# A change to a kernel

A Trainium2 kernel in raw Bass. Each change is traced through the code before it is run; then its result is given, and at the end why.

## The inputs

From the reference program:

~~~python
kernel_name = 'mk_flamingo_gated_d2_seqx_r8_8fa4c2'
~~~

The reference program's inputs, by name, type and shape:

~~~text
x: float32 [4, 256, 128]
ctx_1024: float32 [4, 1601, 128]
itok_BxSx64_0_2047: int32 [4, 256, 64]
g_xattn: float32 [2]
g_ffn: float32 [2]
L0_xattn_W_q: float32 [128, 128]
L0_xattn_W_kv_down: float32 [128, 128]
L0_xattn_W_kv_up: float32 [256, 128]
L0_xattn_W_out: float32 [128, 128]
L0_ffn_W1: float32 [128, 512]
L0_ffn_b1: float32 [512]
L0_ffn_quantum_phases: float32 [512]
L0_ffn_quantum_weights_real: float32 [512]
L0_ffn_quantum_weights_imag: float32 [512]
L0_ffn_W2: float32 [512, 128]
L0_ffn_b2: float32 [128]
L1_xattn_Wq: float32 [128, 1024]
L1_xattn_bq: float32 [1024]
L1_xattn_Wk: float32 [128, 1024]
L1_xattn_bk: float32 [1024]
L1_xattn_Wv: float32 [128, 1024]
L1_xattn_bv: float32 [1024]
L1_xattn_Wo: float32 [1024, 128]
L1_xattn_bo: float32 [128]
L1_xattn_ln_gamma: float32 [128]
L1_xattn_ln_beta: float32 [128]
L1_ffn_w_gate: int32 [384, 128]
L1_ffn_w_up: int32 [384, 128]
L1_ffn_w_down: int32 [128, 384]
~~~

## The kernel

This version passes the check below. Parts that the changes do not touch are left out, as marked.

~~~python
from contextlib import ExitStack
import numpy as np
import concourse.bass as bass
from concourse import mybir
F32 = mybir.dt.float32
F32R = mybir.dt.float32r
BF16 = mybir.dt.bfloat16
I32 = mybir.dt.int32
ALU = mybir.AluOpType
ACT = mybir.ActivationFunctionType
AX = mybir.AxisListType
P = 128
B, SQ, SKV = 4, 256, 1601
ROWS = B * SQ
NT = ROWS // P
QT = SQ // P
EPS = 1e-5
PI = float(np.pi)
# ... lines 19 to 30 left out
SPAD = SKV + 1
# ... lines 32 to 36 left out
PACK = 3 * P + 2
PACKO = P + 1
F0, FC0 = 512, 4
F1, FC1 = 384, 3
MAGIC = 1.5 * 2.0 ** 23
TWO_PI_HI = 6.28125
TWO_PI_LO = 2 * np.pi - 6.28125
PI_DOWN = 3.1415925
def program(nc, x, ctxT, ctx0, idx, gates, wqT, wdT, wuT, woT, w1, b1, theta, wre, wim, w2, b2,
            wqkv, wout, bo, gamma, beta, wgT, wupT, wdnT, out):
    with ExitStack() as stack:
        def sb(name, shape, dt=F32):
            return stack.enter_context(nc.sbuf_tensor(name, shape, dt))
        def sem(name):
            return stack.enter_context(nc.semaphore(name))
        early = ExitStack()
        def eb(name, shape, dt=F32):
            return early.enter_context(nc.sbuf_tensor(name, shape, dt))
        X = sb("X", [P, NT, P])
        XN = sb("XN", [P, NT, P])
        XNT = sb("XNT", [P, ROWS])
        stats = sb("stats", [P, NT, 6])
        mv = sb("mv", [P, NT, 2])
        std = sb("std", [P, NT])
        rstd = sb("rstd", [P, NT])
        ident = sb("ident", [P, P])
        identb = sb("identb", [P, P], BF16)
        gate = sb("gate", [P, 4])
        graw = sb("graw", [P, 4])
        flag = sb("flag", [1, 1], I32)
# ... lines 67 to 73 stand in the diff
        wf = sb("wf", [P, 2 * F1 + FC1 * P])
        Y = sb("Y", [P, NT, P])
        rowv = sb("rowv", [P, 3, P])
        w0 = eb("w0", [P, 5, P])
        C0 = eb("C0", [P, B, KEYS0])
        CKV = eb("CKV", [P, B * KEYS0])
        K0T = eb("K0T", [P, B * KEYS0])
        V0 = eb("V0", [P, B * KT0, P])
        Q0T = eb("Q0T", [P, ROWS])
        headmask = eb("headmask", [P, H0])
        QM = eb("QM", [P, 2, H0, P])
        iota_i = eb("iota_i", [P, KEYS0], I32)
        iota = eb("iota", [P, KEYS0], BF16)
        idxi = eb("idxi", [P, NT, PICK], I32)
        idxf = eb("idxf", [P, NT, PICK])
# ... lines 89 to 101 left out
        O0T = eb("O0T", [P, P])
        flags = eb("flags", [P, 4])
        flagrow = eb("flagrow", [1, P])
        away = eb("away", [P, NT, PICK])
        GC = eb("GC", [P, KEYS0])
        GCKV = eb("GCKV", [P, KEYS0])
        gidx = eb("gidx", [P, PICK])
        gbest = eb("gbest", [P, 2, H0])
        gneg = eb("gneg", [P, H0])
        gshrink = eb("gshrink", [P, 2, H0])
        gpart = eb("gpart", [P, H0])
# ... lines 113 to 131 stand in the diff
        negpart = sb("negpart", [P, 2 * QT, NC])
        negmax = sb("negmax", [P, 2 * QT])
        neghi = sb("neghi", [P, 2 * QT], F32R)
        negsplit = sb("negsplit", [P, 2 * QT, 2])
        sums = sb("sums", [P, SQ])
        recip = sb("recip", [P, SQ])
        ONR = sb("ONR", [P, SQ])
        ON = sb("ON", [P, SQ])
        PS = stack.enter_context(nc.psum_tensor("PS", [P, 8, 512], F32))
        s_x, s_idx, s_w0, s_ff, s_row, s_gate, s_wi = (sem(n) for n in (
            "x_loaded", "idx_loaded", "w0_loaded", "ffn_loaded", "rows_loaded", "gates_loaded",
            "int_weights_loaded"))
        s_const0, s_const = sem("const_cleared"), sem("const_ready")
        s_iota = sem("iota_ready")
        s_tanh = sem("gates_ready")
        s_ln, s_var, s_std, s_rstd, s_xn = (sem(n) for n in (
            "ln_stats", "var_ready", "std_ready", "rstd_ready", "xn_ready"))
        s_tp, s_xnt = sem("xn_transposed"), sem("xnt_stored")
        s_x0 = sem("x_updated")
        s_pro, s_proe = sem("prologue_matmuls"), sem("prologue_stored")
        s_idxf = sem("idx_float")
        s_oh, s_cnt, s_c1, s_log, s_nv, s_mask = (sem(n) for n in (
            "onehot_ready", "counts_ready", "count1_ready", "log_ready", "never_ready", "mask_ready"))
        s_qm = sem("masked_q_ready")
        s_s0, s_t0, s_nb, s_p0, s_pt, s_pts, s_o0, s_rec, s_on0, s_ot, s_ots, s_y0 = (
            sem(n) for n in ("l0_scores", "l0_max", "l0_negmax", "l0_probs", "l0_probsT",
                             "l0_probsT_stored", "l0_out", "l0_recip", "l0_normed", "l0_outT",
                             "l0_outT_stored", "l0_proj"))
        s_range, s_rrow, s_flag = sem("pick_range"), sem("pick_range_row"), sem("flag_ready")
        (g_xl, g_go, g_qm, g_ctx, g_ckv, g_ckvs, g_kv, g_kvs, g_oh, g_cnt, g_c1, g_nv, g_log,
         g_mask, g_s, g_t, g_best, g_shr, g_p, g_pt, g_pts, g_o, g_step, g_norm, g_ot,
         g_ots, g_y, g_x) = (sem("all_" + n) for n in (
            "x_loaded", "block_started", "masked_q", "context", "ckv", "ckv_stored", "kv", "kv_stored",
# ... lines 165 to 172 stand in the diff
        s_wf = sem("int_weights_float")
        s_g, s_gs, s_ht = sem("gate_up_ready"), sem("silu_ready"), sem("h_ready")
        s_ones = sem("l1_constants")
        s_ct = sem("context_loaded")
        s_wp = [sem(f"qkv_weights_loaded{u}") for u in range(2)]
        s_wo = [sem(f"out_weights_loaded{u}") for u in range(2)]
        (s_qp, s_qh, s_ql, s_kp, s_kh, s_kl, s_vp, s_vs, s_ms, s_mr, s_nm, s_nh, s_nl, s_nt, s_nq,
         s_sc, s_pr, s_ph, s_pl, s_pv, s_pvl, s_vl, s_rc, s_nr, s_bv, s_po, s_ya) = (sem(n) for n in (
            "q_projected", "q_high", "q_low", "k_projected", "k_high", "k_low", "v_projected",
            "v_stored", "max_scores", "max_reduced", "negmax_ready", "negmax_high", "negmax_split",
# ... lines 183 to 185 left out
        s_dup = [[sem(f"k_high_twice{u}{half}") for half in range(2)] for u in range(2)]
        s_su = sem("sums_copied")
        s_yi, s_yl, s_yg = sem("y_started"), sem("y_scaled"), sem("y_normed")
        s_out = sem("out_stored")
# ... lines 190 to 193 left out
        def all_blocks(engine, before, tile_start, block, tile_end, after=lambda: None):
# ... lines 195 to 206 left out
        ALLP = AT[:, :, :].rearrange("p f n -> p (f n)").rearrange("p (h k) -> p h k", k=KEYS0)
        def ln_vector(v, k, src, dst):
            for t in range(NT):
                v.bn_stats(stats[:, t, :], src[:, t, :]).then_inc(s_ln, 1)
            v.wait_ge(s_ln, 2 * NT * k + NT)
            for t in range(NT):
                v.bn_aggr(mv[:, t, :], stats[:, t, :]).then_inc(s_ln, 1)
            v.wait_ge(s_ln, 2 * NT * (k + 1))
            v.tensor_scalar(std[:, :], mv[:, :, 1], EPS, None, ALU.add).then_inc(s_var, 1)
# ... lines 216 to 218 left out
            for t in range(NT):
                v.tensor_scalar(dst[:, t, :], src[:, t, :], mv[:, t, 0:1], rstd[:, t:t + 1],
                                ALU.subtract, ALU.mult).then_inc(s_xn, 1)
# ... lines 222 to 224 left out
        def transpose_tensor(pe, k, ln):
            pe.wait_ge(s_xn, NT * (ln + 1))
# ... lines 227 to 239 left out
        def _(sp):
# ... lines 241 to 249 left out
            sp.dma_start(W2[:, :, :], w2.rearrange("(c p) d -> p c d", p=P)).then_inc(s_ff, 16)
            for n, src in enumerate((b1, theta, wre, wim)):
                sp.dma_start(fcol[:, n, :], src).then_inc(s_ff, 16)
# ... lines 253 to 255 left out
            sp.dma_start(wi[:, 0:F1], wgT).then_inc(s_wi, 16)
            sp.dma_start(wi[:, F1:2 * F1], wupT).then_inc(s_wi, 16)
            sp.dma_start(wi[:, 2 * F1:], wdnT).then_inc(s_wi, 16)
            def reload():
                sp.wait_ge(s_x0, NT)
                sp.dma_start(X[:, :, :], x.rearrange("(t p) d -> p t d", p=P)).then_inc(g_xl, 16)
            def load_block(b, t, j, n):
                sp.wait_ge(g_go, n + 1)
                sp.dma_start(GC[:, :], ctx0[b, :, bass.ds(j * KEYS0, KEYS0)]).then_inc(g_ctx, 16)
            all_blocks(sp, reload, nothing, load_block, nothing)
# ... lines 266 to 272 stand in the diff
                sp.dma_start(WP[:, u, :], wqkv[g]).then_inc(s_wp[u], 16)
            def load_out(g, u):
                sp.dma_start(WO[:, u, :], wout[g]).then_inc(s_wo[u], 16)
            def duplicate(s, u):
                for half, (k0, k1) in enumerate(((0, CHUNK[2][0]), (CHUNK[2][0], SPAD))):
                    sp.wait_ge(s_kh, NC * s + 2 * half + 2)
                    for h in range(2):
                        sp.dma_start(KA[HD1:P, u, h, k0:k1].bitcast(F32),
                                     KA[0:HD1, u, h, k0:k1].bitcast(F32)).then_inc(s_dup[u][half], 16)
                    if half == 0:
                        sp.dma_start(QB[0:HD1, u, :, :].bitcast(F32),
                                     QA[0:HD1, u, :, :].bitcast(F32)).then_inc(s_dup[u][half], 16)
            def feed(s, g, u, last=False):
                duplicate(s, u)
                if not last:
                    if not (isinstance(s, int) and s == 0):
                        sp.wait_ge(s_vl, VG * s)
                        sp.wait_ge(s_kl, NC * s)
                        sp.wait_ge(s_ql, s)
                        met()
                    load_pair(g + 1, 1 - u)
                if not (isinstance(s, int) and s < 2):
# ... lines 295 to 303 stand in the diff
                    sp.wait_ge(s_vp, VG * s0)
                    sp.wait_ge(s_qp, s0)
                    load_batch(b)
                    sp.wait_ge(s_vl, VG * s0 - VG)
                    sp.wait_ge(s_kl, NC * s0 - NC)
                    load_pair(0, 0)
                feed(s0, 0, 0)
                feed(s0 + 1, 1, 1)
                with sp.Fori(1, PAIRS // 2 - 1) as j:
                    for u in range(2):
# ... lines 314 to 316 left out
            sp.wait_ge(s_x0, NT * 4)
# ... lines 318 to 320 left out
        def _(pool):
# ... lines 322 to 339 left out
            pool.wait_ge(s_proe, 8)
            def masked_q(t, u):
                q = Q0T[:, bass.ds(t * P, P)]
                pool.tensor_tensor(QM[:, u, :, :],
                                   q.rearrange("p (o n) -> p o n", o=1).to_broadcast([P, H0, P]),
                                   headmask[:, :].rearrange("p (h o) -> p h o", o=1)
                                   .to_broadcast([P, H0, P]), ALU.mult).then_inc(s_qm, 1)
            masked_q(0, 0)
            masked_q(1, 1)
            with pool.Fori(1, NT // 2) as j:
# ... lines 350 to 356 stand in the diff
            pool.wait_ge(s_ones, 2)
            pool.memset(VH[:, :, :, :, HD1:].bitcast(F32), 1.0).then_inc(s_ones, 1)
            pool.wait_ge(s_ones, 3)
            pool.memset(VL[:, :, :, :, HD1:].bitcast(F32), 0.0).then_inc(s_ones, 1)
            pool.wait_ge(s_ones, 4)
            pool.memset(KB[HD1:HD1 + 2, :, :, :].bitcast(F32), 1.0).then_inc(s_ones, 1)
            def low_part(i, u, kt):
                n = NK * i + kt
                pool.wait_ge(s_pr, n + 1)
                if not (isinstance(n, int) and n < 2):
# ... lines 367 to 369 left out
                pool.tensor_tensor(PL[0:m, c, :], PR[0:m, c, :], PH[0:m, c, :].bitcast(F32),
                                   ALU.subtract).then_inc(s_pl, 1)
# ... lines 372 to 380 left out
        def _(pe):
# ... lines 382 to 432 left out
            def out0(t, b, hp):
                pe.wait_ge(s_pts, 8 * t + hp + 1)
                half = hp // 4
                if hp % 4 == 0 and not (isinstance(t, int) and t + half == 0):
                    pe.wait_ge(s_on0, 2 * t + half)
# ... lines 438 to 445 left out
            def tail0(t):
                pe.wait_ge(s_on0, 2 * t + 2)
                if not (isinstance(t, int) and t == 0):
                    pe.wait_ge(s_x0, t)
# ... lines 450 to 471 left out
            with pe.Fori(0, NT // 2 - 1) as j:
                attend0(2 * j + 1, j, 1, True)
                attend0(2 * j + 2, j + 1, 0, True)
            attend0(NT - 1, B - 1, 1, False)
# ... lines 476 to 513 left out
                                             P0T[:, 0, r, kt, :], V0[:, kt, :],
                                             start=(kt == 0), stop=(kt == KT0 - 1))
                    last.then_inc(g_o, 1)
            def project(t):
                pe.wait_ge(g_norm, t + 1)
                pe.transpose(PS[:, 7, 0:P], O0[:, :, :].rearrange("p h e -> p (h e)"), ident[:, :])\
                    .then_inc(g_ot, 1)
                pe.wait_ge(g_ots, t + 1)
                pe.matmul(PS[:, 7, P:2 * P], O0T[:, :], w0[:, 4, :], start=True, stop=True)\
                    .then_inc(g_y, 1)
            all_blocks(pe, nothing, nothing, block, project)
# ... lines 525 to 544 stand in the diff
                def later(i):
                    return not (isinstance(i, int) and i <= 0)
                def q():
                    pe.wait_ge(s_wp[u], 16 * (s // 2 + 1) if isinstance(s, int) else
                               8 * (s - u) + 16)
                    if later(s):
                        pe.wait_ge(s_vl, VG * s - 1)
                    pe.matmul(PS[:, PJ[0], 0:SQ], WP[:, u, 0:P], XB[:, :], start=True, stop=True)\
                        .then_inc(s_qp, 1)
                def k(c):
                    def go():
# ... lines 556 to 564 left out
                        pe.matmul(PS[:, PJ[1 - c % 2], 0:n], WP[:, u, P:2 * P], CT[:, k0:k0 + n],
                                  start=True, stop=True).then_inc(s_kp, 1)
                    return go
                def v(g):
                    def go():
# ... lines 570 to 576 left out
                        for kt in range(4 * g, min(4 * g + 4, NK)):
                            m = TK if kt < NK - 1 else LASTK
                            last = pe.matmul(PS[0:m, PJ[g % 2], (kt % 4) * P:(kt % 4 + 1) * P],
                                             CT[:, kt * TK:kt * TK + m], WP[:, u, 2 * P:3 * P],
# ... lines 581 to 583 left out
                def m(n):
                    def go():
# ... lines 586 to 597 left out
                        pe.matmul(PS[:, MAXB[n % 2], 0:cols], QA[:, u, h, qt * P:(qt + 1) * P],
                                  KA[:, u, h, k0:k0 + cols], start=True, stop=True).then_inc(s_ms, 1)
# ... lines 600 to 607 left out
            def scores(i, u, kt):
# ... lines 609 to 616 left out
                for h in range(2):
                    o = PS[0:m, bank, h * SQ:(h + 1) * SQ]
                    pe.matmul(o, KA[:, u, h, kt * TK:kt * TK + m], QA[:, u, h, :], start=True, stop=False)
# ... lines 620 to 622 left out
            def values_high(i, u, kt, h):
# ... lines 624 to 630 left out
                o = PS[:, OB[u], h * SQ:(h + 1) * SQ]
                p = PH[0:m, (u + kt) % 2, h * SQ:(h + 1) * SQ]
                pe.matmul(o, VH[0:m, u, kt, h, :], p, start=(kt == 0 and h == 0), stop=False,
                          skip_group_check=True)
                last = pe.matmul(o, VL[0:m, u, kt, h, :], p, start=False, stop=False,
                                 skip_group_check=True)
                if h:
                    last.then_inc(s_pv, 1)
            def values_low(i, u, kt):
                pe.wait_ge(s_pl, NK * i + kt + 1)
                m = TK if kt < NK - 1 else LASTK
                for h in range(2):
                    last = pe.matmul(PS[:, OB[u], h * SQ:(h + 1) * SQ], VH[0:m, u, kt, h, :],
                                     PL[0:m, (u + kt) % 2, h * SQ:(h + 1) * SQ], start=False,
                                     stop=(kt == NK - 1), skip_group_check=True)
                last.then_inc(s_pvl, 1)
            def project_pair(i, u):
# ... lines 648 to 654 left out
                for qt in range(QT):
                    last = pe.matmul(PS[:, PJ[1], qt * P:(qt + 1) * P], ON[:, qt * P:(qt + 1) * P],
                                     WO[:, u, 0:P], start=True, stop=True)
                last.then_inc(s_po, 1)
            def step(i, u, first=False, last=False):
                after = {(n, place): [] for n in range(NK) for place in range(3)}
                if not last:
# ... lines 662 to 667 left out
                    for n, at in enumerate(MAXAT):
                        after[at].append(m(n))
                    after[NK - 2, 2].append(rows)
                    after[NK - 1, 2].append(lambda: scores(i + 1, 1 - u, 0))
                if not first:
                    after[6, 0].insert(0, lambda: project_pair(i - 1, 1 - u))
                for kt in range(NK):
                    if kt + 1 < NK:
                        scores(i, u, kt + 1)
                    for piece in after[kt, 0]:
                        piece()
                    values_high(i, u, kt, 0)
                    for piece in after[kt, 1]:
                        piece()
                    values_high(i, u, kt, 1)
                    if kt:
                        values_low(i, u, kt - 1)
                    for piece in after[kt, 2]:
                        piece()
                values_low(i, u, NK - 1)
            pe.wait_ge(s_ones, 5)
            q, k, v, m, rows = side(0, 0)
            q()
            for c in range(NC):
                k(c)()
            for g in range(VG):
                v(g)()
            for n in range(16):
                m(n)()
            rows()
            scores(0, 0, 0)
            step(0, 0, first=True)
            with pe.Fori(0, IT // 2 - 1) as j:
                step(2 * j + 1, 1)
                step(2 * j + 2, 0)
            step(IT - 1, 1, last=True)
            project_pair(IT - 1, 1)
# ... lines 705 to 710 stand in the diff
                    pe.wait_ge(s_ht, n - 1)
                pe.matmul(PS[:, n % 2, :], wf[:, c * P:(c + 1) * P], XNT[:, 512 * half:512 * half + 512],
# ... lines 713 to 727 stand in the diff
            a.activation(gate[:, :], graw[:, :], ACT.Tanh).then_inc(s_tanh, 1)
            ln_scalar(a, 0)
            transpose_scalar(a, 0)
            for n, (dst, bank) in enumerate(((CKV, 0), (CKV, 1), (K0T, 2), (K0T, 3), (V0, 4), (V0, 5),
                                             (Q0T, 0), (Q0T, 1))):
                a.wait_ge(s_pro, n + 1)
                flat = dst[:, :, :].rearrange("p t n -> p (t n)") if dst is V0 else dst[:, :]
                a.activation(flat[:, 512 * (n % 2):512 * (n % 2) + 512], PS[:, bank, :], ACT.Copy)\
                    .then_inc(s_proe, 1)
            def log_counts(t):
                a.wait_ge(s_c1, t + 1)
                a.activation(logc[:, :], count1[:, :], ACT.Ln).then_inc(s_log, 1)
            def exps0(t, u, hp):
# ... lines 741 to 746 left out
                for r in range(2):
                    h = 2 * hp + r
                    last = a.activation(P0[:, hp % 2, r, :], T0[:, hp % 2, r, :], ACT.Exp,
                                        bias=nb0[:, h:h + 1], accum_out=sum0[:, u, h:h + 1])
# ... lines 751 to 770 left out
            with a.Fori(0, NT // 2 - 1) as j:
                attend0(2 * j + 1, 1, True)
                attend0(2 * j + 2, 0, True)
            attend0(NT - 1, 1, False)
            def block(b, t, j, n):
# ... lines 776 to 785 left out
                for h in range(H0):
                    last = a.activation(ALLP[:, h, :], ALLP[:, h, :], ACT.Exp, bias=gneg[:, h:h + 1],
# ... lines 788 to 790 left out
                    a.wait_ge(g_pt, 8 * n + hp + 1)
                    if hp:
                        a.wait_ge(g_o, 8 * n + hp)
                    a.activation(P0T[:, 0, :, :, :].rearrange("p r k n -> p (r k n)"), PS[:, 1, :],
                                 ACT.Copy).then_inc(g_pts, 1)
            def turned(t):
                a.wait_ge(g_ot, t + 1)
                a.activation(O0T[:, :], PS[:, 7, 0:P], ACT.Copy).then_inc(g_ots, 1)
            all_blocks(a, nothing, nothing, block, turned)
            ln_scalar(a, 1)
# ... lines 801 to 819 stand in the diff
            def side(s, u):
                def q():
                    a.wait_ge(s_qp, s + 1)
                    for h in range(2):
                        last = a.activation(QA[0:HD1, u, h, :], PS[HD1 * h:HD1 * h + HD1, 6, 0:SQ],
                                            ACT.Identity,
                                            bias=WP[HD1 * h:HD1 * h + HD1, u, 3 * P:3 * P + 1])
                    last.then_inc(s_qh, 1)
                def k(c):
                    def go():
                        a.wait_ge(s_kp, NC * s + c + 1)
                        k0, n = CHUNK[c]
                        for h in range(2):
                            last = a.activation(KA[0:HD1, u, h, k0:k0 + n],
                                                PS[HD1 * h:HD1 * h + HD1, 7 - c % 2, 0:n],
                                                ACT.Identity,
                                                bias=WP[HD1 * h:HD1 * h + HD1, u, 3 * P + 1:3 * P + 2])
# ... lines 837 to 849 left out
            def exps(i, u, kt):
# ... lines 851 to 857 left out
                a.activation(PH[0:m, c, :], PS[0:m, 2 + c, :], ACT.Exp, scale=SCALE1).then_inc(s_ph, 1)
                a.activation(PR[0:m, c, :], PS[0:m, 2 + c, :], ACT.Exp, scale=SCALE1).then_inc(s_pr, 1)
            def add_bv(i, u):
# ... lines 861 to 864 left out
                a.activation(ON[:, :], ONR[:, :], ACT.Identity, bias=WO[:, u, P:P + 1])\
                    .then_inc(s_bv, 1)
            def step(i, u, first=False, last=False):
# ... lines 868 to 875 left out
                if not first:
                    pieces[5].append(lambda: add_bv(i - 1, 1 - u))
# ... lines 878 to 887 left out
            step(0, 0, first=True)
            with a.Fori(0, IT // 2 - 1) as j:
                step(2 * j + 1, 1)
                step(2 * j + 2, 0)
            step(IT - 1, 1, last=True)
# ... lines 893 to 896 left out
            for n in range(2 * FC1):
                a.wait_ge(s_g, n + 1)
                if n >= 2:
                    a.wait_ge(s_ht, n - 1)
                a.activation(ff[:, n % 2, 0, :], PS[:, n % 2, :], ACT.Silu).then_inc(s_gs, 1)
        @block.vector
        def _(v):
# ... lines 904 to 913 left out
            v.tensor_scalar(flags[:, 3:4], flags[:, 1:2], -1.0, KEYS0 - 1.0, ALU.mult, ALU.add)\
# ... lines 915 to 926 left out
            def count_mask(t, u):
# ... lines 928 to 931 left out
                v.tensor_scalar(never[:, :], PS[:, 6, 0:KEYS0], 0.5, NEVER, ALU.is_lt, ALU.mult)\
# ... lines 933 to 935 left out
                v.scalar_tensor_tensor(mask[:, u, :], logc[:, :], 1.0 / SCALE0, never[:, :],
                                       ALU.mult, ALU.add).then_inc(s_mask, 1)
            def max0(t, u, hp, more):
# ... lines 939 to 946 left out
                for r in range(2):
                    last = v.tensor_tensor_reduce(T0[:, hp % 2, r, :],
                                                  PS[:, hp % 2, r * KEYS0:(r + 1) * KEYS0],
                                                  mask[:, u, :], SCALE0, -3e38, ALU.add, ALU.max,
# ... lines 951 to 953 left out
                v.tensor_scalar(nb0[:, 2 * hp:2 * hp + 2], mx0[:, 2 * hp:2 * hp + 2], -1.0, None,
                                ALU.mult).then_inc(s_nb, 1)
            def norm0(t, u, half):
                v.wait_ge(s_p0, 8 * t + 4 * half + 4)
                v.reciprocal(rec0[:, 8 * half:8 * half + 8], sum0[:, u, 8 * half:8 * half + 8])\
                    .then_inc(s_rec, 1)
                v.wait_ge(s_rec, 2 * t + half + 1)
                v.wait_ge(s_o0, 8 * t + 4 * half + 4)
                if half == 0 and not (isinstance(t, int) and t == 0):
                    v.wait_ge(s_ot, t)
                own = PS[:, 4:6, :].rearrange("p b n -> p (b n)")
                own = bass.AP(own.tensor, own.offset + 64 * half, [own.ap[0], [P + HD0, 8], [1, HD0]])
                v.tensor_tensor(O0[:, 8 * half:8 * half + 8, :], own,
                                rec0[:, 8 * half:8 * half + 8].rearrange("p (h o) -> p h o", o=1)
                                .to_broadcast([P, 8, HD0]), ALU.mult).then_inc(s_on0, 1)
            def add0(t):
                v.wait_ge(s_y0, t + 1)
                xt = X[:, bass.ds(t, 1), :].rearrange("p o n -> p (o n)")
                v.scalar_tensor_tensor(xt, PS[:, 7, P:2 * P], gate[:, 0:1], xt, ALU.mult, ALU.add)\
                    .then_inc(s_x0, 1)
# ... lines 974 to 994 left out
            with v.Fori(0, NT // 2 - 1) as j:
                attend0(2 * j + 1, 1, True)
                attend0(2 * j + 2, 0, True)
            attend0(NT - 1, 1, False)
# ... lines 999 to 1004 left out
            def true_picks():
                done(v.tensor_scalar(away[:, :, :], idxf[:, :, :], 0.0, float(SKV), ALU.is_lt,
                                     ALU.mult), 5)
                done(v.tensor_tensor(idxf[:, :, :], idxf[:, :, :], away[:, :, :], ALU.add), 6)
# ... lines 1009 to 1011 left out
            def tile_start(t):
                v.tensor_tensor(QM[:, 0, :, :],
# ... lines 1014 to 1016 left out
                                .to_broadcast([P, H0, P]), ALU.mult).then_inc(g_qm, 1)
                v.tensor_scalar(gbest[:, 1, :], mx0[:, :], 0.0, -3e38, ALU.mult, ALU.add)
                v.memset(gsum[:, :], 0.0).then_inc(g_step, 1)
                v.memset(gacc[:, :, :], 0.0).then_inc(g_step, 1)
                v.tensor_scalar(gidx[:, :], idxf[:, bass.ds(t, 1), :].rearrange("p o k -> p (o k)"),
                                float(KEYS0), None, ALU.add).then_inc(g_step, 1)
            def block(b, t, j, n):
                base = t * PER_TILE + SO_FAR + TILE_STEPS + j * BLOCK_STEPS
                v.wait_ge(g_step, base)
                v.tensor_scalar(gidx[:, :], gidx[:, :], float(KEYS0), None, ALU.subtract)\
# ... lines 1027 to 1034 left out
                v.tensor_scalar(never[:, :], PS[:, 6, 0:KEYS0], 0.5, NEVER, ALU.is_lt, ALU.mult)\
# ... lines 1036 to 1038 left out
                v.scalar_tensor_tensor(mask[:, 0, :], logc[:, :], 1.0 / SCALE0, never[:, :],
                                       ALU.mult, ALU.add).then_inc(g_mask, 1)
                v.wait_ge(g_mask, n + 1)
                for hp in range(8):
                    v.wait_ge(g_s, 8 * n + hp + 1)
                    v.tensor_tensor(ALLP[:, 2 * hp:2 * hp + 2, :],
                                    PS[:, 0, :].rearrange("p (r k) -> p r k", k=KEYS0),
                                    mask[:, 0:1, :].to_broadcast([P, 2, KEYS0]), ALU.add)\
                        .then_inc(g_t, 1)
                v.wait_ge(g_t, 8 * n + 8)
                done(v.tensor_scalar(ALLP[:, :, :], ALLP[:, :, :], SCALE0, None, ALU.mult), base + 1)
                done(v.tensor_reduce(mx0[:, :], ALLP[:, :, :], AX.X, ALU.max), base + 2)
                done(v.tensor_tensor(gbest[:, 0, :], mx0[:, :], gbest[:, 1, :], ALU.max), base + 3)
                v.tensor_scalar(gneg[:, :], gbest[:, 0, :], -1.0, None, ALU.mult).then_inc(g_step, 1)
                done(v.tensor_tensor(gshrink[:, 0, :], gbest[:, 1, :], gbest[:, 0, :], ALU.subtract),
# ... lines 1054 to 1059 left out
                for half in range(2):
                    own = PS[:, 2 + 2 * half:4 + 2 * half, :].rearrange("p b n -> p (b n)")
                    own = bass.AP(own.tensor, own.offset + 64 * half,
                                  [own.ap[0], [P + HD0, 8], [1, HD0]])
                    last = v.tensor_copy(gown[:, 8 * half:8 * half + 8, :], own)
                last.then_inc(g_step, 1)
                done(v.tensor_tensor(gacc[:, :, :], gacc[:, :, :],
                                     gshrink[:, 1, :].rearrange("p (h o) -> p h o", o=1)
                                     .to_broadcast([P, H0, HD0]), ALU.mult), base + 7)
                v.tensor_tensor(gacc[:, :, :], gacc[:, :, :], gown[:, :, :], ALU.add)\
                    .then_inc(g_step, 1)
                done(v.tensor_tensor(gsum[:, :], gsum[:, :], gshrink[:, 1, :], ALU.mult), base + 9)
                v.tensor_tensor(gsum[:, :], gsum[:, :], gpart[:, :], ALU.add).then_inc(g_step, 1)
            def tile_end(t):
                base = t * PER_TILE + SO_FAR + PER_TILE
                v.wait_ge(g_step, base - 1)
                done(v.reciprocal(rec0[:, :], gsum[:, :]), base)
                v.tensor_tensor(O0[:, :, :], gacc[:, :, :],
                                rec0[:, :].rearrange("p (h o) -> p h o", o=1)
                                .to_broadcast([P, H0, HD0]), ALU.mult).then_inc(g_norm, 1)
                v.wait_ge(g_y, t + 1)
                xt = X[:, bass.ds(t, 1), :].rearrange("p o n -> p (o n)")
                v.scalar_tensor_tensor(xt, PS[:, 7, P:2 * P], gate[:, 0:1], xt, ALU.mult, ALU.add)\
                    .then_inc(g_x, 1)
            v.wait_ge(s_x0, NT)
# ... lines 1085 to 1096 stand in the diff
                chain(v.scalar_tensor_tensor(dst, tmp, -TWO_PI_HI, src, ALU.mult, ALU.add))
                chain(v.scalar_tensor_tensor(dst, tmp, -TWO_PI_LO, dst, ALU.mult, ALU.add))
            reduce_angle(trig[:, 1, :], fcol[:, 1, :], trig[:, 0, :])
            chain(v.tensor_scalar(trig[:, 3, :], trig[:, 1, :], PI / 2, None, ALU.add))
            chain(v.tensor_scalar(trig[:, 0, :], trig[:, 3, :], PI, -2 * PI, ALU.is_gt, ALU.mult))
            chain(v.tensor_tensor(trig[:, 3, :], trig[:, 3, :], trig[:, 0, :], ALU.add))
            v.tensor_scalar(trig[:, 3, :], trig[:, 3, :], PI_DOWN, -PI_DOWN, ALU.min, ALU.max)\
# ... lines 1104 to 1143 stand in the diff
                if bias:
                    v.tensor_tensor(yb[:, n, :, :], y, B2[:, :].rearrange("p (o d) -> p o d", o=1)
                                    .to_broadcast([P, 4, P]), ALU.add).then_inc(s_yb, 1)
                    v.wait_ge(s_yb, n + 1)
                    y = yb[:, n, :, :]
                xs = X[:, 4 * (n % 2):4 * (n % 2) + 4, :]
                v.scalar_tensor_tensor(xs, y, gate[:, g:g + 1], xs, ALU.mult, ALU.add)\
                    .then_inc(s_x0, 4)
            for n in range(2):
                add_ffn(n, 2, True, 2)
            v.wait_ge(s_x0, 2 * NT)
            ln_vector(v, 2, X, XN)
            v.wait_ge(s_row, 16 * 3)
# ... lines 1157 to 1164 stand in the diff
                def q():
                    v.wait_ge(s_qh, s + 1)
                    for h in range(2):
                        last = v.scalar_tensor_tensor(
                            QA[HD1:P, u, h, :], PS[HD1 * h:HD1 * h + HD1, 6, 0:SQ],
                            WP[HD1 * h:HD1 * h + HD1, u, 3 * P:3 * P + 1],
                            QA[0:HD1, u, h, :].bitcast(F32), ALU.add, ALU.subtract)
                    last.then_inc(s_ql, 1)
                def k(c):
                    def go():
                        v.wait_ge(s_kh, NC * s + c + 1)
                        k0, n = CHUNK[c]
                        for h in range(2):
                            last = v.scalar_tensor_tensor(
                                KB[0:HD1, u, h, k0:k0 + n], PS[HD1 * h:HD1 * h + HD1, 7 - c % 2, 0:n],
                                WP[HD1 * h:HD1 * h + HD1, u, 3 * P + 1:3 * P + 2],
                                KA[0:HD1, u, h, k0:k0 + n].bitcast(F32), ALU.add, ALU.subtract)
                        last.then_inc(s_kl, 1)
                    return go
                def low(g):
                    def go():
# ... lines 1186 to 1188 left out
                        v.tensor_tensor(VL[0:n, u, k0:k1, :, 0:HD1],
                                        PS[0:n, 6 + g % 2, 0:(k1 - k0) * P]
                                        .rearrange("p (k h d) -> p k h d", h=2, d=HD1),
                                        VH[0:n, u, k0:k1, :, 0:HD1].bitcast(F32), ALU.subtract)\
# ... lines 1193 to 1204 left out
                def split():
# ... lines 1206 to 1214 left out
                    v.tensor_tensor(negsplit[:, :, 1], negmax[:, :], neghi[:, :].bitcast(F32),
                                    ALU.subtract).then_inc(s_nl, 1)
                def store():
                    v.wait_ge(s_nt, s + 1)
                    for h in range(2):
                        last = v.tensor_copy(QB[HD1:HD1 + 2, u, h, :], PS[0:2, 0, h * SQ:(h + 1) * SQ])
                    last.then_inc(s_nq, 1)
                return q, k, low, m, split, store
            def copy_sums(i, u):
# ... lines 1224 to 1226 left out
                for h in range(2):
                    last = v.tensor_copy(sums[HD1 * (1 - h):HD1 * (2 - h), :],
                                         PS[HD1:P, 4 + u, h * SQ:(h + 1) * SQ])
# ... lines 1230 to 1235 left out
            def normalise(i, u):
# ... lines 1237 to 1239 left out
                for h in range(2):
                    last = v.tensor_tensor(ONR[HD1 * h:HD1 * h + HD1, :],
                                           PS[0:HD1, 4 + u, h * SQ:(h + 1) * SQ],
                                           recip[HD1 * (1 - h):HD1 * (2 - h), :], ALU.mult)
                last.then_inc(s_nr, 1)
            def add_pair(i, b):
# ... lines 1246 to 1249 left out
                v.tensor_tensor(y, y, PS[:, 7, 0:QT * P], ALU.add).then_inc(s_ya, 1)
            def step(i, u, b_prev, first=False, last=False):
                pieces = {n: [] for n in range(NK + 1)}
                if not last:
# ... lines 1254 to 1257 left out
                    for n, (kt, place) in enumerate(MAXAT):
                        pieces[kt].append(m(n))
                    for g in range(VG):
                        pieces[9 + g].append(low(g))
# ... lines 1262 to 1281 left out
            step(0, 0, 0, first=True)
            with v.Fori(0, B - 1) as b:
                with v.Fori(0, PAIRS // 2) as j:
                    step(PAIRS * b + 2 * j + 1, 1, b)
                    step(PAIRS * b + 2 * j + 2, 0, b)
            with v.Fori(0, PAIRS // 2 - 1) as j:
                step(PAIRS * (B - 1) + 2 * j + 1, 1, B - 1)
                step(PAIRS * (B - 1) + 2 * j + 2, 0, B - 1)
            step(IT - 1, 1, B - 1, last=True)
# ... lines 1291 to 1296 left out
            v.wait_ge(s_xn, 4 * NT)
            v.tensor_tensor(Y[:, :, :], Y[:, :, :], rowv[:, 1:2, :].to_broadcast([P, NT, P]),
                            ALU.mult).then_inc(s_yl, 1)
            v.wait_ge(s_yl, 1)
            v.tensor_tensor(Y[:, :, :], Y[:, :, :], rowv[:, 2:3, :].to_broadcast([P, NT, P]),
                            ALU.add).then_inc(s_yg, 1)
            v.wait_ge(s_yg, 1)
            v.scalar_tensor_tensor(X[:, :, :], Y[:, :, :], gate[:, 1:2], X[:, :, :],
                                   ALU.mult, ALU.add).then_inc(s_x0, NT)
            v.wait_ge(s_x0, 3 * NT)
            ln_vector(v, 4, X, XN)
            for n in range(2 * FC1):
                v.wait_ge(s_gs, n + 1)
                v.tensor_tensor(AT[:, n // 2, 512 * (n % 2):512 * (n % 2) + 512], ff[:, n % 2, 0, :],
                                PS[:, 2 + n % 2, :], ALU.mult).then_inc(s_ht, 1)
            for n in range(2, 4):
                add_ffn(n, 3, False, 4)
def kernel(**inputs):
# ... lines 1315 to 1319 left out
    ctxT = g["ctx_1024"].transpose(0, 2, 1)
    pair = lambda w: w.reshape(P, PAIRS, P).transpose(1, 0, 2)
    cols = lambda v: v.reshape(PAIRS, P, 1)
    arrays = {
        "x": g["x"].reshape(ROWS, P),
        "ctxT": _np.concatenate([ctxT, ctxT[:, :, -1:]], axis=2),
        "ctx0": _np.concatenate([ctxT, _np.zeros((B, P, BLOCKS * KEYS0 - SKV), ctxT.dtype)], axis=2),
# ... lines 1327 to 1330 left out
        "w1": g["L0_ffn_W1"], "b1": g["L0_ffn_b1"].reshape(FC0, P).T,
        "theta": g["L0_ffn_quantum_phases"].reshape(FC0, P).T,
        "wre": g["L0_ffn_quantum_weights_real"].reshape(FC0, P).T,
        "wim": g["L0_ffn_quantum_weights_imag"].reshape(FC0, P).T,
# ... lines 1335 to 1342 left out
        "wdnT": g["L1_ffn_w_down"].reshape(P, FC1, P).transpose(2, 1, 0).reshape(P, FC1 * P),
# ... lines 1344 to 1351 left out
    return r.results[0]["out_0"].reshape(B, SQ, P)
~~~

## The check

Each version is built for the chip and then run in the instruction-level simulator with its race detector on. The run must end, and the outputs must be finite and agree with the reference within bounds. A version can fail by a data race, a semaphore race, a deadlock, NaN or inf, wrong values, a read of memory that it has not written, or a refusal by the build. The simulator fills memory that was never written with NaN and refuses most reads of bytes that still belong to an earlier tile. The race detector takes semaphore waits and drains, with what follows from them, as order. Queue order serves between TensorE's matmuls and transposes, except in the row-tile case below; on another engine it does not order a compute instruction's write after an earlier compute instruction's read, whatever the distance. It also counts as data races, when nothing orders them, two engines on one PSUM bank and 32-partition quadrant, reads included; two matmuls from different row tiles of one tiling mode into one bank and quadrant; and two Pool instructions in which different Q7 cores both read or both write the same 16 partitions, the cores being counted from each operand's start partition. A wait on an engine's compute instruction covers its earlier compute instructions. Most reads of SBUF or PSUM bytes last written under another tensor's name are refused, padding included.

## Change 1, to the kernel above

~~~diff
--- before.py
+++ after.py
@@ -67,7 +67,7 @@
         W1 = sb("W1", [P, F0])
         W2 = sb("W2", [P, FC0, P])
         fcol = sb("fcol", [P, 4, FC0])
-        trig = sb("trig", [P, 8, FC0])
+        trig = sb("trig", [P, 9, FC0])
         B2 = sb("B2", [P, P])
         yb = sb("yb", [P, 2, 4, P])
         wi = sb("wi", [P, 2 * F1 + FC1 * P], I32)
@@ -113,19 +113,19 @@
         gsum = eb("gsum", [P, H0])
         gacc = eb("gacc", [P, H0, HD0])
         gown = eb("gown", [P, H0, HD0])
-        ff = eb("ff", [P, 2, 5, 512])
+        ff = eb("ff", [P, 3, 5, 512])
         AT = eb("AT", [P, FC0, ROWS])
         early.close()
-        CT = sb("CT", [P, SPAD])
-        XB = sb("XB", [P, SQ])
-        WP = sb("WP", [P, 2, PACK])
-        WO = sb("WO", [P, 2, PACKO])
-        KA = sb("KA", [P, 2, 2, SPAD], F32R)
         KB = sb("KB", [P, 2, 2, SPAD], F32R)
-        QA = sb("QA", [P, 2, 2, SQ], F32R)
         QB = sb("QB", [P, 2, 2, SQ], F32R)
         VH = sb("VH", [P, 2, NK, 2, P], F32R)
         VL = sb("VL", [P, 2, NK, 2, P], F32R)
+        CT = sb("CT", [P, SPAD])
+        WP = sb("WP", [P, 2, PACK])
+        XB = sb("XB", [P, SQ])
+        WO = sb("WO", [P, 2, PACKO])
+        KA = sb("KA", [P, 2, 2, SPAD], F32R)
+        QA = sb("QA", [P, 2, 2, SQ], F32R)
         PR = sb("PR", [P, 2, 2 * SQ])
         PH = sb("PH", [P, 2, 2 * SQ], F32R)
         PL = sb("PL", [P, 2, 2 * SQ], F32R)
@@ -165,8 +165,9 @@
             "onehot", "counts", "count1", "never", "log", "mask", "scores", "max", "best",
             "shrink", "probs", "probsT", "probsT_stored", "out", "vector_step",
             "normed", "outT", "outT_stored", "projected", "x_updated"))
+        s_red = sem("angle_reduced")
         s_h, s_hid, s_dv, s_sin, s_act, s_q, s_fy, s_yb = (sem(n) for n in (
-            "hidden_ready", "hidden_stored", "dve_step", "sin_ready", "act_ready", "q_ready",
+            "hidden_ready", "hidden_stored", "angle_ready", "sin_ready", "act_ready", "q_ready",
             "ffn_out", "ffn_biased"))
         s_dv2 = sem("dve_chain")
         s_th, s_ths = sem("theta_reduced"), sem("theta_sin")
@@ -266,7 +267,8 @@
             def met():
                 sp.wait_ge(s_xnt, 6)
             def load_batch(b):
-                sp.dma_start(CT[:, :], ctxT[b]).then_inc(s_ct, 16)
+                if b:
+                    sp.dma_start(CT[:, :], ctxT[b]).then_inc(s_ct, 16)
                 sp.dma_start(XB[:, :], XNT[:, bass.ds(b * SQ, SQ)]).then_inc(s_ct, 16)
                 sp.wait_ge(s_ct, 32 * (b + 1))
             def load_pair(g, u):
@@ -295,9 +297,11 @@
                     sp.wait_ge(s_po, s - 1)
                     met()
                 load_out(g, u)
+            sp.wait_ge(s_xn, 2 * NT)
+            sp.dma_start(CT[:, :], ctxT[0]).then_inc(s_ct, 16)
+            load_pair(0, 0)
             sp.wait_ge(s_xnt, 6)
             load_batch(0)
-            load_pair(0, 0)
             for b in range(B):
                 s0 = PAIRS * b
                 if b:
@@ -350,7 +354,14 @@
                 for u in range(2):
                     pool.wait_ge(s_s0, 8 * (2 * j + u - 1))
                     masked_q(2 * j + u, u)
-            pool.wait_ge(s_x0, 2 * NT)
+            pool.wait_ge(s_xn, 2 * NT)
+            for n in range(8):
+                pool.wait_ge(s_red, n + 1)
+                if n:
+                    pool.wait_ge(s_dv, n)
+                pool.tensor_scalar(ff[:, n % 3, 2, :], ff[:, n % 3, 1, :], PI_DOWN, -PI_DOWN, ALU.min,
+                                   ALU.max).then_inc(s_dv, 1)
+            pool.wait_ge(s_dv, 8)
             pool.memset(KB[HD1:, :, :, :].bitcast(F32), 0.0).then_inc(s_ones, 1)
             pool.wait_ge(s_ones, 1)
             pool.memset(QB[HD1:, :, :, :].bitcast(F32), 0.0).then_inc(s_ones, 1)
@@ -525,20 +536,26 @@
             transpose_tensor(pe, 1, 1)
             pe.wait_ge(s_xnt, 4)
             pe.wait_ge(s_ff, 16 * 7)
+            def second(n):
+                f, half = n // 2, n % 2
+                pe.wait_ge(s_act, n + 1)
+                for t in range(4 * half, 4 * half + 4):
+                    last = pe.matmul(PS[:, 2 + half, (t % 4) * P:(t % 4 + 1) * P],
+                                     AT[:, f, t * P:(t + 1) * P], W2[:, f, :],
+                                     start=(f == 0 and t % 4 == 0), stop=(f == FC0 - 1),
+                                     skip_group_check=True)
+                if f == FC0 - 1:
+                    last.then_inc(s_fy, 1)
             for n in range(8):
                 f, half = n // 2, n % 2
                 if n >= 2:
-                    pe.wait_ge(s_hid, n - 1)
+                    pe.wait_ge(s_hid, 2 * n - 2)
                 pe.matmul(PS[:, n % 2, :], W1[:, f * P:(f + 1) * P], XNT[:, 512 * half:512 * half + 512],
                           start=True, stop=True).then_inc(s_h, 1)
-            pe.wait_ge(s_act, 8)
-            for t in range(NT):
-                for f in range(FC0):
-                    last = pe.matmul(PS[:, 2 + t // 4, (t % 4) * P:(t % 4 + 1) * P],
-                                     AT[:, f, t * P:(t + 1) * P], W2[:, f, :],
-                                     start=(f == 0), stop=(f == FC0 - 1))
-                if t % 4 == 3:
-                    last.then_inc(s_fy, 1)
+                if n >= 4:
+                    second(n - 4)
+            for n in range(4, 8):
+                second(n)
             transpose_tensor(pe, 2, 2)
             MAXB, SCB, OB, PJ = (0, 1), (2, 3), (4, 5), (6, 7)
             def side(s, u):
@@ -705,6 +722,17 @@
             transpose_tensor(pe, 3, 4)
             pe.wait_ge(s_xnt, 8)
             pe.wait_ge(s_wf, 1)
+            def down(n):
+                c, half = n // 2, n % 2
+                pe.wait_ge(s_ht, n + 1)
+                for t in range(4 * half, 4 * half + 4):
+                    last = pe.matmul(PS[:, 4 + half, (t % 4) * P:(t % 4 + 1) * P],
+                                     AT[:, c, t * P:(t + 1) * P],
+                                     wf[:, 2 * F1 + c * P:2 * F1 + (c + 1) * P],
+                                     start=(c == 0 and t % 4 == 0), stop=(c == FC1 - 1),
+                                     skip_group_check=True)
+                if c == FC1 - 1:
+                    last.then_inc(s_fy, 1)
             for n in range(2 * FC1):
                 c, half = n // 2, n % 2
                 if n >= 2:
@@ -713,15 +741,10 @@
                           start=True, stop=True)
                 pe.matmul(PS[:, 2 + n % 2, :], wf[:, F1 + c * P:F1 + (c + 1) * P],
                           XNT[:, 512 * half:512 * half + 512], start=True, stop=True).then_inc(s_g, 1)
-            pe.wait_ge(s_ht, 2 * FC1)
-            for t in range(NT):
-                for c in range(FC1):
-                    last = pe.matmul(PS[:, 4 + t // 4, (t % 4) * P:(t % 4 + 1) * P],
-                                     AT[:, c, t * P:(t + 1) * P],
-                                     wf[:, 2 * F1 + c * P:2 * F1 + (c + 1) * P],
-                                     start=(c == 0), stop=(c == FC1 - 1))
-                if t % 4 == 3:
-                    last.then_inc(s_fy, 1)
+                if n >= 2:
+                    down(n - 2)
+            for n in range(2 * FC1 - 2, 2 * FC1):
+                down(n)
         @block.scalar
         def _(a):
             a.wait_ge(s_gate, 16)
@@ -801,19 +824,25 @@
             a.wait_ge(s_th, 2)
             a.activation(trig[:, 4:6, :], trig[:, 2:4, :], ACT.Sin).then_inc(s_ths, 1)
             transpose_scalar(a, 1)
-            for n in range(9):
+            a.wait_ge(s_th, 3)
+            for n in range(10):
                 if n < 8:
+                    f, u = n // 2, n % 3
                     a.wait_ge(s_h, n + 1)
-                    if n >= 2:
-                        a.wait_ge(s_act, n - 1)
-                    a.activation(ff[:, n % 2, 0, :], PS[:, n % 2, :], ACT.Identity,
-                                 bias=fcol[:, 0, n // 2:n // 2 + 1]).then_inc(s_hid, 1)
-                if n:
-                    m = n - 1
-                    a.wait_ge(s_dv, 5 * m + 5)
-                    a.activation(ff[:, m % 2, 3, :], ff[:, m % 2, 2, :], ACT.Sin).then_inc(s_sin, 1)
+                    if n >= 3:
+                        a.wait_ge(s_act, n - 2)
+                    a.activation(ff[:, u, 0, :], PS[:, n % 2, :], ACT.Identity,
+                                 bias=fcol[:, 0, f:f + 1]).then_inc(s_hid, 1)
+                    a.activation(ff[:, u, 1, :], PS[:, n % 2, :], ACT.Identity, scale=0.1,
+                                 bias=trig[:, 8, f:f + 1]).then_inc(s_hid, 1)
+                if 1 <= n < 9:
+                    a.wait_ge(s_dv, n)
+                    a.activation(ff[:, (n - 1) % 3, 3, :], ff[:, (n - 1) % 3, 2, :], ACT.Sin)\
+                        .then_inc(s_sin, 1)
+                if n >= 2:
+                    m = n - 2
                     a.wait_ge(s_q, m + 1)
-                    a.activation(AT[:, m // 2, 512 * (m % 2):512 * (m % 2) + 512], ff[:, m % 2, 4, :],
+                    a.activation(AT[:, m // 2, 512 * (m % 2):512 * (m % 2) + 512], ff[:, m % 3, 4, :],
                                  ACT.Relu).then_inc(s_act, 1)
             ln_scalar(a, 2)
             transpose_scalar(a, 2)
@@ -1085,12 +1114,11 @@
             all_blocks(v, true_picks, tile_start, block, tile_end, lambda: v.wait_ge(g_x, NT))
             ln_vector(v, 1, X, XN)
             v.wait_ge(s_ff, 16 * 7)
-            class Steps:
-                n = 0
+            links = []
             def chain(ins):
-                Steps.n += 1
+                links.append(1)
                 ins.then_inc(s_dv2, 1)
-                v.wait_ge(s_dv2, Steps.n)
+                v.wait_ge(s_dv2, len(links))
             def reduce_angle(dst, src, tmp):
                 chain(v.tensor_scalar(tmp, src, 1 / (2 * PI), MAGIC, ALU.mult, ALU.add))
                 chain(v.tensor_scalar(tmp, tmp, MAGIC, None, ALU.subtract))
@@ -1104,40 +1132,32 @@
                 .then_inc(s_th, 1)
             v.tensor_scalar(trig[:, 2, :], trig[:, 1, :], PI_DOWN, -PI_DOWN, ALU.min, ALU.max)\
                 .then_inc(s_th, 1)
+            v.scalar_tensor_tensor(trig[:, 8, :], fcol[:, 0, :], 0.1, trig[:, 1, :], ALU.mult, ALU.add)\
+                .then_inc(s_th, 1)
             v.wait_ge(s_ths, 1)
             chain(v.tensor_tensor(trig[:, 0, :], trig[:, 5, :], fcol[:, 2, :], ALU.mult))
             chain(v.tensor_tensor(trig[:, 7, :], trig[:, 4, :], fcol[:, 3, :], ALU.mult))
             chain(v.tensor_tensor(trig[:, 0, :], trig[:, 0, :], trig[:, 7, :], ALU.add))
             chain(v.tensor_tensor(trig[:, 0, :], trig[:, 0, :], fcol[:, 3, :], ALU.mult))
             chain(v.tensor_scalar(trig[:, 6, :], trig[:, 0, :], 0.1, None, ALU.mult))
-            def angle(n):
-                f, u = n // 2, n % 2
-                v.wait_ge(s_hid, n + 1)
-                hid, arg, tmp = ff[:, u, 0, :], ff[:, u, 1, :], ff[:, u, 4, :]
-                step = 5 * n
-                if n >= 2:
-                    v.wait_ge(s_act, n - 1)
-                v.tensor_scalar(arg, hid, 0.1, trig[:, 1, f:f + 1], ALU.mult, ALU.add).then_inc(s_dv, 1)
-                v.wait_ge(s_dv, step + 1)
-                v.tensor_scalar(tmp, arg, 1 / (2 * PI), MAGIC, ALU.mult, ALU.add).then_inc(s_dv, 1)
-                v.wait_ge(s_dv, step + 2)
-                chain(v.tensor_scalar(tmp, tmp, MAGIC, None, ALU.subtract))
-                v.scalar_tensor_tensor(arg, tmp, -TWO_PI_HI, arg, ALU.mult, ALU.add).then_inc(s_dv, 1)
-                v.wait_ge(s_dv, step + 3)
-                v.scalar_tensor_tensor(arg, tmp, -TWO_PI_LO, arg, ALU.mult, ALU.add).then_inc(s_dv, 1)
-                v.wait_ge(s_dv, step + 4)
-                v.tensor_scalar(ff[:, u, 2, :], arg, PI_DOWN, -PI_DOWN, ALU.min, ALU.max)\
-                    .then_inc(s_dv, 1)
             for n in range(9):
                 if n < 8:
-                    angle(n)
+                    v.wait_ge(s_hid, 2 * n + 2)
+                    arg, tmp = ff[:, n % 3, 1, :], ff[:, n % 3, 4, :]
+                    chain(v.tensor_scalar(tmp, arg, 1 / (2 * PI), MAGIC, ALU.mult, ALU.add))
+                    chain(v.tensor_scalar(tmp, tmp, MAGIC, None, ALU.subtract))
+                    chain(v.scalar_tensor_tensor(arg, tmp, -TWO_PI_HI, arg, ALU.mult, ALU.add))
+                    v.scalar_tensor_tensor(arg, tmp, -TWO_PI_LO, arg, ALU.mult, ALU.add)\
+                        .then_inc(s_red, 1)
                 if n:
                     m = n - 1
+                    v.wait_ge(s_red, m + 1)
                     v.wait_ge(s_sin, m + 1)
-                    v.wait_ge(s_dv, 5 * m + 5)
-                    v.scalar_tensor_tensor(ff[:, m % 2, 4, :], ff[:, m % 2, 3, :],
-                                           trig[:, 6, m // 2:m // 2 + 1], ff[:, m % 2, 0, :],
+                    v.scalar_tensor_tensor(ff[:, m % 3, 4, :], ff[:, m % 3, 3, :],
+                                           trig[:, 6, m // 2:m // 2 + 1], ff[:, m % 3, 0, :],
                                            ALU.mult, ALU.add).then_inc(s_q, 1)
+            v.wait_ge(s_wi, 16 * 3)
+            v.tensor_scalar(wf[:, :], wi[:, :], 1.0 / 127.0, None, ALU.mult).then_inc(s_wf, 1)
             def add_ffn(n, g, bias, base):
                 y = PS[:, base + n % 2, :].rearrange("p (t d) -> p t d", d=P)
                 v.wait_ge(s_fy, n + 1)
@@ -1157,8 +1177,6 @@
             v.wait_ge(s_xn, 3 * NT)
             v.tensor_tensor(Y[:, :, :], XN[:, :, :], rowv[:, 0:1, :].to_broadcast([P, NT, P]), ALU.add)\
                 .then_inc(s_yi, 1)
-            v.wait_ge(s_wi, 16 * 3)
-            v.tensor_scalar(wf[:, :], wi[:, :], 1.0 / 127.0, None, ALU.mult).then_inc(s_wf, 1)
             v.wait_ge(s_ones, 5)
             v.wait_ge(s_yi, 1)
             def side(s, u):
~~~

### Trace

1. Hunks in order.
- `trig` grows to 9 rows and `ff` to 3 slots (+10240 bytes). The late tensors are reordered to `KB, QB, VH, VL, CT, WP, XB, WO, KA, QA`.
- `s_red` is new, and `s_dv` is renamed.
- SP: `CT` of batch 0 and `load_pair(0, 0)` go out at `s_xn` 16.
- Pool: waits on `s_xn`, does eight clamps on `ff`, then the memsets.
- PE: `second` interleaves layer 0's FFN output into banks 2 and 3, and `down` does the same for banks 4 and 5.
- Scalar: two Identity activations per trip, three `ff` slots, ten trips.
- Vector: list-counted `chain`, `trig[:, 8]`, a shorter angle part, and `wf` conversion moved earlier.

2. Layout. `KB` is 2·2·1602·4 = 25632 bytes and `QB` 4096. `VH` and `VL`, with NK = 13, are 26624 each, so they end at 82976. `CT` adds 6408 to reach 89384 and `WP` 3088 to reach 92472. These offsets count from the start of the overlaid area, with padding ignored. Do the early writes into them hit `ff` or `AT`, which the FFN still uses? The printed early tensors from `w0` through `iota` take 2560 + 5·4096 + 64 + 16384 + 1024 + 512 = 41024 bytes. After them come the index tensors and lines 89 to 101, which hold at least `T0`, `P0`, `P0T`, masks and one-hots. Their sizes are left out, so the start of `ff` cannot be formed. `XB`, loaded only after `s_xnt` 6, is placed just after `WP`. This point stays open on the printed lines and shows no overlap.

3. The other early tensors under `CT`, `WP` and the memsets: are they finished at `s_xn` 16? `ln_vector(v, 1, ...)` follows `all_blocks(v, ...)`, whose end waits `g_x`, and the ordinary path ends at `s_x0` NT. The add reads bank 7, written by a matmul that waited for the stored `O0T`, so Scalar and PE accesses are behind it. Pool's masked Q was consumed by PE's scores. Both new waits, `sp.wait_ge(s_xn, 2 * NT)` and Pool's, therefore cover them.

4. Removed Pool wait `s_x0` 2·NT: it kept the memsets behind the whole FFN. Now `pool.wait_ge(s_dv, 8)` stands there. The last FFN matmuls may still read `AT` and Scalar may still read `ff`; only the placement in step 2 matters. The clamps use partitions from 0 and the `KB` memset starts at 64, where Q7 cores differ. The `s_dv` 8 wait orders them, and between clamps `s_dv` n does.

5. SP counts. `CT` adds 16 and `XB` adds 16, then `wait_ge(s_ct, 32)` needs both in full. For b = 1, `if b:` loads both, reaching 64. `s_wp[0]` receives one 16 for pair 0 as before. `WP` is written before any PE read because `q()` waits for its semaphore. `XB` still follows `s_xnt` 6.

6. Angle constants. `trig[:, 8]` is in bounds. It is 0.1·b1 plus the reduced theta, finished by a chained write. Its increment makes `s_th` 3 and Scalar waits 3. Then `0.1 * PS + trig8` equals the old 0.1·(PS + b1) + theta, apart from rounding. A [P,1] bias and an immediate scale are legal for the activation.

7. Hidden bank reuse. Each trip gives `s_hid` 2. PE at n = 2 waits 2, which is both readers of bank 0; at n = 5 it waits 8, both readers of trip 3; at n = 7 it waits 12, trip 5. Vector waits 2, 10 and 16 at n = 0, 4 and 7, so both outputs of its own trip are present.

8. Slot reuse for n = 3, slot 0. Scalar waits `s_act` 1, the relu of trip 0. That relu waited `s_q` 1, so Vector's reads of rows 0 and 3 are done; `s_dv` 1 had covered Pool's read of row 1. Vector then writes row 4 after `s_hid` 8, behind the relu. Pool writes row 2 after `s_red` 4, which descends from that same `s_act` wait and hence follows sin 0. Trip 7 against trip 4 is the same with `s_act` 5.

9. Vector's own hazards. Does the unchained last reduction leave its read of `tmp` unordered with the later write of row 4? `v.wait_ge(s_red, m + 1)` stands before that write. In-place `arg` updates have a chain wait before them. Program order alone is relied on nowhere there; the Trainium skill's VectorE page warns that the DRAIN does not make a same-engine read-after-write safe, and these waits supply it.

10. Progress. Scalar trip 1 issues hid 1, then sin 0, needing `s_dv` 1, fed by `s_red` 1 from Vector trip 0. Vector trip 1 reduces 1 and gives q 0 from sin 0. Scalar trip 2 issues hid 2, sin 1 (`s_dv` 2), relu 0. Scalar trip 3 has `s_act` 1, then sin 2 on Vector trip 2, whose `s_hid` 6 came before. PE at n = 4 issues hidden 4 before waiting for relu 0; at n = 7 it waits for relu 3, made in Scalar trip 5, needing only hidden 5. Trips 8 and 9 issue sin 7 and relus 6 and 7. No cycle appears.

11. Interleaved accumulation in bank 2. The first matmul for f = 0, t = 0 has start; t = 1, 2, 3 do not. The Trainium skill's PSUM page says a starting matmul clears the whole bank's bits over the quadrants it writes, and a later one overwrites where bits are clear. All 128 partitions are written in disjoint columns, so f = 0 overwrites and f = 1, 2, 3 add. Half 1 has its own bank 3. `AT` columns 512·half match `s_act` n+1. `s_fy` rises at n = 6 for bank 2 and n = 7 for bank 3, so `add_ffn` reads bank 2 while PE writes only bank 3.

12. `down`: the same flags in banks 4 and 5, one starting matmul per bank. `s_ht` n+1 covers the read half of `AT`. PE at n = 2 needs `s_ht` 1, then runs `down(0)`; at n = 5 it needs 4, then runs `down(3)`; the last two follow the loop. `s_fy` becomes 3 and 4 as `add_ffn(2)` and `(3)` expect. Vector no longer reads banks 4 and 5 by then, as its LN follows them.

13. `wf` is converted after `s_wi` 48 and read only after `s_wf` 1 at the end; it lies in no overlaid area. Pool's clamp reads and writes SBUF with immediates, legal there. The `ff` growth cannot be totalled; the printed persistent tensors are near 37 KB and no limit is visibly near.

14. Weighing. Semaphore values, slot rotation, flags and progress close. The riskiest new accesses are the early `CT` and `WP` loads and the memsets over the old early area. For dead tensors, `s_xn` 2·NT closes them; for `ff` and `AT` they rely on an offset in left-out lines. A data race there is the leading alternative; the forecast is that the version passes.

Verdict before the run: it passes the check (chance of passing: 77 in 100).

### Result

The version failed with a data race.

~~~text
RaceCondition: Single-core race (core 0)
READ(XB) without proper synchronization with prior op WRITE(XB) that updates context_loaded to 32, but this READ only waited on context_loaded >= 16. The prior op is SDMA packets on HWDGE queue of SP (qSPDynamicHW) engines 0,1,2,3,4,5,6,7,8,9,10,11,12,13,14,15 (#23 on engine 0).
Prior Instruction I-134 :  SP DMACopy wait:S[xnt_stored]>=6 out=[dt.float32@XB_set:[[256, 128], [1, 256]]] in=[dt.float32@XNT_set:[[1024, 128], [1, 256]]] queue=qSPDynamicHW mode=Copy oob_is_err=True cce_op=AluOpType.bypass single_packet=False ant_dge_precooked=False  update:S[context_loaded]+=16
Current Instruction I-2246 :  PE Matmult wait:S[qkv_weights_loaded0]>=16 out=[dt.float32@PS_set+3072:[[4096, 128], [1, 256]]] in=[dt.float32@XB_set:[[256, 128], [1, 256]], dt.float32@WP_set:[[772, 128], [1, 128]]] start_tensor_calc=True stop_tensor_calc=True tile_size=(128, 128) tile_position=(0, 0)  update:S[q_projected]++1
~~~

## Trying a fix

I-134 on SP writes XB and brings `s_ct` (context_loaded) to 32; PE's first `q()`, I-2246, reads XB after `s_wp[0]` 16, which reaches only `s_ct` 16, the count for CT. Before the change SP ran `load_batch(0)`, including `sp.wait_ge(s_ct, 32)`, and only then `load_pair(0, 0)`, so the weight wait carried XB along. Hoisting `load_pair(0, 0)` above `sp.wait_ge(s_xnt, 6)` removed that link. Later batches still load the pair after their `s_ct` wait, and pair 1 is issued from `feed` behind `load_batch(0)`. A repair must order XB's arrival before the first PE read. A PE wait for `s_ct` 32 ahead of `side(0, 0)` supplies it, covers the CT reads too, and keeps both early loads; moving the pair load back would undo one.

~~~diff
--- before.py
+++ after.py
@@ -704,4 +704,5 @@
                 values_low(i, u, NK - 1)
             pe.wait_ge(s_ones, 5)
+            pe.wait_ge(s_ct, 32)
             q, k, v, m, rows = side(0, 0)
             q()
~~~

PE now has both DMAs of batch 0 behind it before the first projection. The next increments of `s_ct`, for batch 1, are issued after SP waits for `s_vp` and `s_qp`, hence after this PE wait, so they do not race with it. SP needs only `s_xnt` 6 for XB, so no cycle arises. The remaining risk is a fault hidden behind this one, in the layer 1 attention under the new layout or in `down`. Chance of passing: 88 in 100.

The patched version passed the check.

The run confirms that `pe.wait_ge(s_ct, 32)` closes the race, though the patched version was not run on a chip. It cures the fault and gives up neither early load. Moving `load_pair(0, 0)` back was not run.

## Why change 1 failed

A matmul needs proof that each of its operands has landed, and the semaphore of one DMA proves nothing of a DMA issued after it. The Trainium skill's DMA page gives the rule: only the full completion count shows that the data has landed. Before the change the wait at the end of `load_batch(0)`, ahead of the weight load, protected these lines.

A chip could be harmed too: nothing makes the matmul wait for the copy, so it can read what `XB`'s bytes held before the copy.

The trace in hindsight. Step 5 has the gap. It says "`WP` is written before any PE read because `q()` waits for its semaphore. `XB` still follows `s_xnt` 6." That orders `WP` before its reader, but for `XB` it fixes only when the copy starts. What proves to PE that `XB` has landed was not asked; SP's own wait for 32 does not hold PE.

The printed `q()` has `XB[:, :]` as its moving operand, and its first-trip wait names only `s_wp[u]`. The hunk that moves `load_pair(0, 0)` above `load_batch(0)` shows the order being lost. Both were visible before the run.

Step 14 therefore called the semaphore values closed when this one was not. It put the leftover race risk on `ff` and `AT` under the early loads; the message names neither, and the patched version leaves those loads and the layout as they are and passes. The byte sums in step 2 and the `s_hid` and `s_act` counts in steps 7 and 8 recount correctly.

To carry over. When a DMA is moved ahead of another DMA or a wait on its issuing queue, list every consumer that waits only on the moved DMA's semaphore, and check what now proves that its other operands have landed.
